# A change to a kernel

A Trainium2 kernel in raw Bass. Each change is traced through the code before it is run; then its result is given, and at the end why.

## The inputs

From the reference program:

~~~python
kernel_name = 'mk_rec_standalone_d1_rec_r8_6c65bb'
~~~

The reference program's inputs, by name, type and shape:

~~~text
r_dense_x: float32 [512, 13]
r_cat_idx: int32 [512, 26]
L0_rec_emb_table: float32 [26, 12500, 128]
L0_rec_Wd1: float32 [13, 512]
L0_rec_bd1: float32 [512]
L0_rec_Wd2: float32 [512, 256]
L0_rec_bd2: float32 [256]
L0_rec_Wdf: float32 [256, 128]
L0_rec_bdf: float32 [128]
L0_rec_Wt1: float32 [479, 1024]
L0_rec_bt1: float32 [1024]
L0_rec_Wt2: float32 [1024, 1024]
L0_rec_bt2: float32 [1024]
L0_rec_Wt3: float32 [1024, 512]
L0_rec_bt3: float32 [512]
L0_rec_Wt4: float32 [512, 256]
L0_rec_bt4: float32 [256]
L0_rec_Wo: float32 [256, 1]
L0_rec_bo: float32 [1]
~~~

## The kernel

This version passes the check below.

~~~python
import concourse.bass as bass
from concourse import mybir
from contextlib import ExitStack
F32 = mybir.dt.float32
F32R = mybir.dt.float32r
I32 = mybir.dt.int32
U32 = mybir.dt.uint32
ALU = mybir.AluOpType
ACT = mybir.ActivationFunctionType
P = 128
N_CAT, N_CONT, E, VOCAB = 26, 13, 128, 12500
BATCH = 512
TILES = BATCH // P
NZ = N_CAT + 1
HALF = NZ // 2
PAIRS = NZ * HALF
PAIR_CHUNKS = 3
IC = NZ // PAIR_CHUNKS
PC = IC * HALF
Q = 4
GROUPS = P // Q
ROUND = 8
ROUNDS = GROUPS // ROUND
ZG = 4
Z_GROUPS = [(f, min(ZG, N_CAT - f)) for f in range(0, N_CAT, ZG)]
NG = len(Z_GROUPS)
BOT = [N_CONT, 512, 256, E]
TOP = [PAIRS + E, 1024, 1024, 512, 256]
M1, M2, M3 = (n // P for n in TOP[1:4])
HALF2 = TOP[2] // 2
STAGES = 4
SPLIT_LOADS = M1 + M2 // 2
COLS = {}
_at = 0
for _name, _n in (("bd1", 4), ("bd2", 2), ("bdf", 1), ("bt1", M1), ("bt2", M2), ("bt3", M3), ("bo", 1)):
    COLS[_name] = _at
    _at += _n
N_SMALL = _at
def at_least(engine, sem, n):
    if n > 0:
        engine.wait_ge(sem, n)
def build(nc, x_t, cat_idx, emb, small, rows4, wd1, wd2, wdf, wt1, wt2, wt3, wt4, out):
    ctx = ExitStack()
    with ctx:
        def sb(name, shape, dt=F32, where=ctx):
            return where.enter_context(nc.sbuf_tensor(name, shape, dt))
        def pb(name, shape, dt=F32):
            return ctx.enter_context(nc.psum_tensor(name, shape, dt))
        def sem(name):
            return ctx.enter_context(nc.semaphore(name))
        w1 = sb("w1", [P, 4, TOP[1]])
        w2h = sb("w2h", [P, M1, TOP[2]], F32R)
        w2l = sb("w2l", [P, M1, TOP[2]], F32R)
        w3h = sb("w3h", [P, M2, TOP[3]], F32R)
        w3l = sb("w3l", [P, M2, TOP[3]], F32R)
        w4 = sb("w4", [P, M3, TOP[4]])
        sm = sb("sm", [P, N_SMALL])
        b4_wo = sb("b4_wo", [P, 2, TOP[4]])
        rows = [sb(f"rows{h}", [P, N_CAT, E]) for h in range(2)]
        zt = sb("zt", [P, GROUPS, Q, 32])
        s_ij = sb("s_ij", [P, NZ, GROUPS])
        xb = sb("xb", [P, NZ + HALF, 32])
        xp = sb("xp", [P, NZ, HALF])
        xt = sb("xt", [P, PAIR_CHUNKS, P])
        dense_t = sb("dense_t", [P, BATCH])
        ident = sb("ident", [P, P])
        idx = sb("idx", [P, TILES, N_CAT], I32)
        idx_neg = sb("idx_neg", [P, TILES, N_CAT], I32)
        idx_clip = sb("idx_clip", [P, TILES, N_CAT], I32)
        idx_wrap = sb("idx_wrap", [P, TILES, N_CAT], I32)
        row_of = sb("row_of", [P, TILES, N_CAT], I32)
        base = sb("base", [P, TILES, N_CAT], I32)
        act = sb("act", [P, 4, P])
        a3 = sb("a3", [P, M3, P])
        z4 = sb("z4", [P, 2, TOP[4]])
        logits = sb("logits", [P, TILES])
        probs = sb("probs", [P, TILES])
        with ExitStack() as early:
            xc = sb("xc", [N_CONT, BATCH], where=early)
            wd1_sb = sb("wd1_sb", [N_CONT, BOT[1]], where=early)
            wd2_sb = sb("wd2_sb", [P, 4, BOT[2]], where=early)
            wdf_sb = sb("wdf_sb", [P, 2, BOT[3]], where=early)
            h1 = sb("h1", [P, 4, BATCH], where=early)
            h2 = sb("h2", [P, 2, BATCH], where=early)
            stage01 = sb("stage01", [P, 1, 1024], where=early)
        a1h = sb("a1h", [P, M1, P], F32R)
        a1l = sb("a1l", [P, M1, P], F32R)
        a2h = sb("a2h", [P, M2, P], F32R)
        a2l = sb("a2l", [P, M2, P], F32R)
        raw = sb("raw", [P, 2, HALF2])
        stage = [rows[1][:, 8 * i:8 * i + 8, :].rearrange("p f e -> p (f e)") for i in range(3)]
        stage += [stage01[:, i, :] for i in range(1)]
        tp = pb("tp", [P, 2, 512])
        gp = pb("gp", [P, 4, 512])
        mp = pb("mp", [P, 2, 512])
        idx_in = sem("idx_in")
        small_in = sem("small_in")
        bottom_in = sem("bottom_in")
        wd2_in = sem("wd2_in")
        w1_in = sem("w1_in")
        w4_in = sem("w4_in")
        stage_in = [sem(f"stage_in{i}") for i in range(STAGES)]
        base_made = sem("base_made")
        ident_made = sem("ident_made")
        zt_zeroed = sem("zt_zeroed")
        idx_step = sem("idx_step")
        gathered = [[sem(f"gathered{h}_{g}") for g in range(NG)] for h in range(2)]
        bot_ready = sem("bot_ready")
        bot_out = sem("bot_out")
        w_hi = sem("w_hi")
        w_lo = sem("w_lo")
        ft_ready = sem("ft_ready")
        zt_act = sem("zt_act")
        zt_dve = sem("zt_dve")
        gram_ready = sem("gram_ready")
        ex_act = sem("ex_act")
        ex_dve = sem("ex_dve")
        xb_ready = sem("xb_ready")
        xp_ready = sem("xp_ready")
        pairs_ready = sem("pairs_ready")
        xt_ready = sem("xt_ready")
        l1_ready = sem("l1_ready")
        l1_out = sem("l1_out")
        a_hi = sem("a_hi")
        a_lo = sem("a_lo")
        l2_ready = sem("l2_ready")
        l3_ready = sem("l3_ready")
        raw_ready = sem("raw_ready")
        turned = sem("turned")
        relu_act = sem("relu_act")
        relu_dve = sem("relu_dve")
        a3_ready = sem("a3_ready")
        l4_ready = sem("l4_ready")
        z4_ready = sem("z4_ready")
        logits_ready = sem("logits_ready")
        probs_ready = sem("probs_ready")
        out_done = sem("out_done")
        table = emb.rearrange("c v e -> (c v) e")
        def stage_view(n):
            return stage[n % STAGES]
        def w_hi_of(n):
            return w2h[:, n, :] if n < M1 else w3h[:, 2 * (n - M1):2 * (n - M1) + 2, :].rearrange("p k n -> p (k n)")
        def w_lo_of(n):
            return w2l[:, n, :] if n < M1 else w3l[:, 2 * (n - M1):2 * (n - M1) + 2, :].rearrange("p k n -> p (k n)")
        def bias(name, m):
            return sm[:, COLS[name] + m:COLS[name] + m + 1]
        block = ctx.enter_context(nc.Block())
        @block.sync
        def _(sp):
            sp.dma_start(idx[:], cat_idx.rearrange("(t p) c -> p t c", p=P)).then_inc(idx_in, 16)
            sp.dma_start(xc[:], x_t).then_inc(bottom_in, 16)
            sp.dma_start(wd1_sb[:], wd1).then_inc(bottom_in, 16)
            sp.dma_start(sm[:], small).then_inc(small_in, 16)
            sp.dma_start(wd2_sb[:], wd2.rearrange("(k p) n -> p k n", p=P)).then_inc(wd2_in, 16)
            sp.dma_start(wdf_sb[:], wdf.rearrange("(k p) n -> p k n", p=P)).then_inc(wd2_in, 16)
            sp.dma_start(b4_wo[:].rearrange("p a n -> p (a n)"),
                         bass.AP(tensor=rows4.tensor, offset=rows4.offset, ap=[[0, P], [1, 2 * TOP[4]]])).then_inc(small_in, 16)
            def load_stage(n):
                at_least(sp, w_lo, n - STAGES + 1)
                if n < M1:
                    src, dst = wt2[n * P:(n + 1) * P, :], stage_view(n)
                else:
                    k = 2 * (n - M1)
                    src = wt3[k * P:(k + 2) * P, :].rearrange("(k p) n -> p k n", p=P)
                    dst = stage_view(n).rearrange("p (k n) -> p k n", k=2)
                sp.dma_start(dst, src).then_inc(stage_in[n % STAGES], 16)
            for n in range(SPLIT_LOADS):
                load_stage(n)
            for c in range(PAIR_CHUNKS):
                sp.dma_start(w1[0:PC, c, :], wt1[c * PC:(c + 1) * PC, :]).then_inc(w1_in, 16)
            sp.dma_start(w1[:, 3, :], wt1[PAIRS:PAIRS + E, :]).then_inc(w1_in, 16)
            sp.dma_start(w4[:], wt4.rearrange("(k p) n -> p k n", p=P)).then_inc(w4_in, 16)
            for t in range(TILES):
                sp.wait_ge(probs_ready, t + 1)
                sp.dma_start(out[t * P:(t + 1) * P, :], probs[:, t:t + 1]).then_inc(out_done, 16)
            sp.wait_ge(out_done, 16 * TILES)
        @block.gpsimd
        def _(pool):
            pool.iota(base[:], pattern=[[0, TILES], [VOCAB, N_CAT]], base=0, channel_multiplier=0).then_inc(base_made, 1)
            pool.memset(ident[:], 0.0).then_inc(ident_made, 1)
            pool.wait_ge(ident_made, 1)
            pool.affine_select(out=ident[:], in_=ident[:], compare_op=ALU.not_equal, fill=1.0, base=0,
                               pattern=[[-1, P]], channel_multiplier=1).then_inc(ident_made, 1)
            pool.wait_ge(idx_step, 4)
            for t in range(TILES):
                if t == 1:
                    pool.wait_ge(w_lo, SPLIT_LOADS)
                at_least(pool, ft_ready, NG * (t - 1))
                for g, (f0, nf) in enumerate(Z_GROUPS):
                    for f in range(f0, f0 + nf):
                        pool.indirect_dma_start(
                            out=rows[t % 2][:, f, :], out_offset=None, in_=table,
                            in_offset=bass.IndirectOffsetOnAxis(ap=row_of[:, t, f:f + 1].bitcast(U32), axis=0),
                        ).then_inc(gathered[t % 2][g], 16)
        @block.tensor
        def _(pe):
            pe.wait_ge(bottom_in, 32)
            n = 0
            for m in range(4):
                at_least(pe, bot_out, n - 1)
                pe.matmul(mp[:, n % 2, :], wd1_sb[:, m * P:(m + 1) * P], xc[:], start=True, stop=True).then_inc(bot_ready, 1)
                n += 1
            pe.wait_ge(wd2_in, 32)
            for m in range(2):
                at_least(pe, bot_out, n - 1)
                for k in range(4):
                    if m == 0:
                        pe.wait_ge(bot_out, k + 1)
                    last = pe.matmul(mp[:, n % 2, :], wd2_sb[:, k, m * P:(m + 1) * P], h1[:, k, :], start=(k == 0), stop=(k == 3))
                last.then_inc(bot_ready, 1)
                n += 1
            for k in range(2):
                pe.wait_ge(bot_out, 4 + k + 1)
                last = pe.matmul(mp[:, n % 2, :], wdf_sb[:, k, :], h2[:, k, :], start=(k == 0), stop=(k == 1))
            last.then_inc(bot_ready, 1)
            pe.wait_ge(ident_made, 2)
            def transpose_features(t):
                for g, (f0, nf) in enumerate(Z_GROUPS):
                    pe.wait_ge(gathered[t % 2][g], 16 * nf * (t // 2 + 1))
                    if g < 4:
                        at_least(pe, ex_act, ROUNDS * t)
                        at_least(pe, ex_dve, ROUNDS * t)
                    elif g % 2 == 0:
                        pe.wait_ge(zt_act, 4 * t + g // 2 - 1)
                    else:
                        pe.wait_ge(zt_dve, 4 * t + g // 2)
                    for f in range(nf):
                        last = pe.transpose(gp[:, g % 4, f * P:(f + 1) * P], rows[t % 2][:, f0 + f, :], ident[:])
                    last.then_inc(ft_ready, 1)
            def gram(t):
                pe.wait_ge(zt_act, 4 * t + 4)
                pe.wait_ge(zt_dve, 4 * t + 4)
                for r in range(ROUNDS):
                    if r >= 2:
                        pe.wait_ge(ex_act, ROUNDS * t + r - 1)
                        pe.wait_ge(ex_dve, ROUNDS * t + r - 1)
                    for k in range(ROUND):
                        g = ROUND * r + k
                        bank = 2 * (r % 2) + k // 4
                        last = pe.matmul(gp[:, bank, Q * NZ * (k % 4):Q * NZ * (k % 4 + 1)],
                                         zt[:, g, :, :].rearrange("p q f -> p (q f)"), zt[:, g, :, 0:NZ], start=True, stop=True)
                    last.then_inc(gram_ready, 1)
            def transpose_pairs(t):
                pe.wait_ge(xp_ready, t + 1)
                for c in range(PAIR_CHUNKS):
                    src = xp[:, IC * c:IC * (c + 1), :].rearrange("p i d -> p (i d)")
                    last = pe.transpose(tp[0:PC, 0, c * P:(c + 1) * P], src, ident[:])
                last.then_inc(pairs_ready, 1)
            def layer_1(t):
                if t == 0:
                    pe.wait_ge(w1_in, 64)
                for m in range(M1):
                    cols = slice(m * P, (m + 1) * P)
                    if m == 1:
                        at_least(pe, z4_ready, t)
                    if m >= 2:
                        pe.wait_ge(l1_out, M1 * t + m - 1)
                    pe.matmul(mp[:, m % 2, 0:P], w1[:, 3, cols], dense_t[:, t * P:(t + 1) * P], start=True, stop=False)
                    if m == 0:
                        pe.wait_ge(xt_ready, t + 1)
                    for k in range(PAIR_CHUNKS):
                        last = pe.matmul(mp[:, m % 2, 0:P], w1[0:PC, k, cols], xt[0:PC, k, :], start=False, stop=(k == PAIR_CHUNKS - 1))
                    last.then_inc(l1_ready, 1)
            def product(o, ah, al, wh, wl, k, n, cols):
                pe.matmul(o, al[:, k, :], wh[:, k, cols], start=(k == 0), stop=False)
                pe.matmul(o, ah[:, k, :], wl[:, k, cols], start=False, stop=False)
                return pe.matmul(o, ah[:, k, :], wh[:, k, cols], start=False, stop=(k == n - 1))
            def turn(t, h):
                pe.wait_ge(raw_ready, 3 * t + h + 1)
                if h == 1:
                    pe.wait_ge(relu_act, 4 * t + 2)
                    pe.wait_ge(relu_dve, 4 * t + 2)
                if h == 2:
                    pe.wait_ge(relu_act, 4 * t + 4)
                for c in range(4):
                    o = tp[:, c // 2, (c % 2) * P:(c % 2 + 1) * P] if h < 2 else tp[:, 0, c * P:(c + 1) * P]
                    last = pe.transpose(o, raw[:, h % 2, c * P:(c + 1) * P], ident[:])
                last.then_inc(turned, 1)
            def layers_2_3(t):
                if t == 0:
                    pe.wait_ge(w_lo, M1)
                for h in range(2):
                    pe.wait_ge(l1_out, M1 * t + 7 + h)
                    for k in range(M1):
                        if h == 0 and k % 2 == 0:
                            pe.wait_ge(a_lo, 8 * t + k // 2 + 1)
                        if h == 1 and k == 4:
                            turn(t, 0)
                        last = product(mp[:, h, :], a1h, a1l, w2h, w2l, k, M1, slice(h * HALF2, (h + 1) * HALF2))
                    last.then_inc(l2_ready, 1)
                if t == 0:
                    pe.wait_ge(w_lo, SPLIT_LOADS)
                for k in range(M2):
                    if k == 4:
                        turn(t, 1)
                    if k % 2 == 0:
                        pe.wait_ge(a_lo, 8 * t + 4 + k // 2 + 1)
                    last = product(mp[:, 0, :], a2h, a2l, w3h, w3l, k, M2, slice(0, TOP[3]))
                last.then_inc(l3_ready, 1)
            def layer_4(t):
                turn(t, 2)
                pe.wait_ge(raw_ready, 3 * t + 2)
                if t == 0:
                    pe.wait_ge(w4_in, 16)
                for k in range(M3):
                    pe.wait_ge(a3_ready, M3 * t + k + 1)
                    last = pe.matmul(mp[:, 1, 0:TOP[4]], a3[:, k, :], w4[:, k, :], start=(k == 0), stop=(k == M3 - 1))
                last.then_inc(l4_ready, 1)
            transpose_features(0)
            gram(0)
            for t in range(TILES):
                transpose_pairs(t)
                layer_1(t)
                layers_2_3(t)
                if t + 1 < TILES:
                    transpose_features(t + 1)
                    gram(t + 1)
                layer_4(t)
        def extract(copy, r, q):
            b = 2 * (r % 2)
            src = gp[32 * q:32 * q + 32, b:b + 2, 0:4 * Q * NZ].rearrange("p k (g c) -> p k g c", g=4)[:, :, :, NZ * q:NZ * (q + 1)]
            dst = s_ij[32 * q:32 * q + 32, :, ROUND * r:ROUND * (r + 1)].rearrange("p j (k g) -> p k g j", k=2)
            return copy(dst, src)
        def evacuate_features(copy, g):
            f0, nf = Z_GROUPS[g]
            return copy(zt[:, :, :, f0:f0 + nf].rearrange("p g q f -> p f q g"),
                        gp[:, g % 4, 0:nf * P].rearrange("p (f q g) -> p f q g", f=nf, q=Q))
        @block.scalar
        def _(sc):
            def split_hi(n):
                sc.wait_ge(stage_in[n % STAGES], 16 * (n // STAGES + 1))
                sc.copy(w_hi_of(n), stage_view(n)).then_inc(w_hi, 1)
            sc.wait_ge(small_in, 32)
            n_split = 0
            for n in range(7):
                name, dst = (("bd1", h1[:, n, :]) if n < 4 else ("bd2", h2[:, n - 4, :]) if n < 6 else ("bdf", dense_t[:]))
                sc.wait_ge(bot_ready, n + 1)
                sc.activation(dst, mp[:, n % 2, :], ACT.Relu, bias=bias(name, n if n < 4 else n - 4 if n < 6 else 0)).then_inc(bot_out, 1)
                if n >= 2:
                    split_hi(n_split)
                    n_split += 1
            def features_and_gram(t):
                for g in range(0, NG, 2):
                    sc.wait_ge(ft_ready, NG * t + g + 1)
                    evacuate_features(sc.copy, g).then_inc(zt_act, 1)
                    if t == 0 and g == 0:
                        for n in range(n_split, SPLIT_LOADS):
                            split_hi(n)
                at_least(sc, xb_ready, 2 * t)
                for r in range(ROUNDS):
                    sc.wait_ge(gram_ready, ROUNDS * t + r + 1)
                    extract(sc.copy, r, 0)
                    extract(sc.copy, r, 1).then_inc(ex_act, 1)
            sc.wait_ge(zt_zeroed, 1)
            features_and_gram(0)
            for t in range(TILES):
                for m in range(M1):
                    sc.wait_ge(l1_ready, M1 * t + m + 1)
                    at_least(sc, a_lo, 8 * t + m // 2 - 1)
                    sc.activation(act[:, m % 4, :], mp[:, m % 2, 0:P], ACT.Relu, bias=bias("bt1", m)).then_inc(l1_out, 1)
                for h in range(2):
                    sc.wait_ge(l2_ready, 2 * t + h + 1)
                    sc.copy(raw[:, h, :], mp[:, h, :]).then_inc(raw_ready, 1)
                    sc.wait_ge(turned, 3 * t + h + 1)
                    sc.wait_ge(a_lo, 8 * t + 4 + 2 * h)
                    for c in range(2):
                        sc.activation(act[:, c, :], tp[:, 0, c * P:(c + 1) * P], ACT.Relu, bias=bias("bt2", 4 * h + c)).then_inc(relu_act, 1)
                sc.wait_ge(l3_ready, t + 1)
                sc.copy(raw[:, 0, :], mp[:, 0, :]).then_inc(raw_ready, 1)
                if t + 1 < TILES:
                    features_and_gram(t + 1)
                sc.wait_ge(turned, 3 * t + 3)
                for c in range(M3):
                    sc.activation(a3[:, c, :], tp[:, 0, c * P:(c + 1) * P], ACT.Relu, bias=bias("bt3", c)).then_inc(a3_ready, 1)
                sc.wait_ge(logits_ready, t + 1)
                sc.activation(probs[:, t:t + 1], logits[:, t:t + 1], ACT.Sigmoid, bias=bias("bo", 0)).then_inc(probs_ready, 1)
        @block.vector
        def _(ve):
            ve.wait_ge(idx_in, 16)
            ve.tensor_scalar(idx_clip[:], idx[:], float(-VOCAB), float(VOCAB - 1), ALU.max, ALU.min).then_inc(idx_step, 1)
            ve.wait_ge(idx_step, 1)
            ve.tensor_scalar(idx_neg[:], idx_clip[:], 0.0, float(VOCAB), ALU.is_lt, ALU.mult).then_inc(idx_step, 1)
            ve.wait_ge(idx_step, 2)
            ve.tensor_tensor(idx_wrap[:], idx_clip[:], idx_neg[:], ALU.add).then_inc(idx_step, 1)
            ve.wait_ge(idx_step, 3)
            ve.wait_ge(base_made, 1)
            ve.tensor_tensor(row_of[:], idx_wrap[:], base[:], ALU.add).then_inc(idx_step, 1)
            ve.memset(zt[:, :, :, NZ:32], 0.0).then_inc(zt_zeroed, 1)
            def split_lo(n):
                ve.wait_ge(w_hi, n + 1)
                ve.tensor_tensor(w_lo_of(n), stage_view(n), w_hi_of(n).bitcast(F32), ALU.subtract).then_inc(w_lo, 1)
            for n in range(4):
                split_lo(n)
            ve.wait_ge(small_in, 32)
            ve.wait_ge(bot_out, 7)
            def last_layer(t):
                ve.wait_ge(l4_ready, t + 1)
                ve.tensor_tensor(z4[:, 0, :], mp[:, 1, 0:TOP[4]], b4_wo[:, 0, :], ALU.add).then_inc(z4_ready, 1)
                ve.wait_ge(z4_ready, t + 1)
                ve.scalar_tensor_tensor(out=z4[:, 1, :], in0=z4[:, 0, :], scalar=0.0, in1=b4_wo[:, 1, :], op0=ALU.max,
                                        op1=ALU.mult, accum_out=logits[:, t:t + 1]).then_inc(logits_ready, 1)
            def features_and_gram(t):
                at_least(ve, gram_ready, ROUNDS * t)
                ve.tensor_copy(zt[:, :, :, N_CAT].rearrange("p g q -> p q g"),
                               dense_t[:, t * P:(t + 1) * P].rearrange("p (q g) -> p q g", q=Q)).then_inc(zt_dve, 1)
                for g in range(1, NG, 2):
                    ve.wait_ge(ft_ready, NG * t + g + 1)
                    evacuate_features(ve.tensor_copy, g).then_inc(zt_dve, 1)
                    if t == 0 and g == 1:
                        for n in range(4, SPLIT_LOADS):
                            split_lo(n)
                for r in range(ROUNDS):
                    ve.wait_ge(gram_ready, ROUNDS * t + r + 1)
                    extract(ve.tensor_copy, r, 2)
                    extract(ve.tensor_copy, r, 3).then_inc(ex_dve, 1)
                ve.wait_ge(ex_act, ROUNDS * (t + 1))
                ve.wait_ge(ex_dve, ROUNDS * (t + 1))
                ve.transpose(xb[:, 0:NZ, :].rearrange("p j i -> p (j i)"), s_ij[:].rearrange("p j g -> p (j g)")).then_inc(xb_ready, 1)
                ve.transpose(xb[:, NZ:NZ + HALF, :].rearrange("p j i -> p (j i)"), s_ij[:, 0:HALF, :].rearrange("p j g -> p (j g)")).then_inc(xb_ready, 1)
                ve.wait_ge(xb_ready, 2 * (t + 1))
                flat = xb[:].rearrange("p j i -> p (j i)")
                diagonals = bass.AP(tensor=flat.tensor, offset=flat.offset + 32, ap=[list(flat.ap[0]), [33, NZ], [32, HALF]])
                ve.tensor_copy(xp[:], diagonals).then_inc(xp_ready, 1)
            def split(t, n, ah, al, k, src):
                ve.tensor_copy(ah[:, k:k + 2, :], src).then_inc(a_hi, 1)
                ve.wait_ge(a_hi, 8 * t + n + 1)
                ve.tensor_tensor(al[:, k:k + 2, :], src, ah[:, k:k + 2, :].bitcast(F32), ALU.subtract).then_inc(a_lo, 1)
            features_and_gram(0)
            for t in range(TILES):
                ve.wait_ge(pairs_ready, t + 1)
                ve.tensor_copy(xt[0:PC, :, :], tp[0:PC, 0, 0:PAIR_CHUNKS * P].rearrange("p (c b) -> p c b", c=PAIR_CHUNKS)).then_inc(xt_ready, 1)
                if t >= 1:
                    last_layer(t - 1)
                for n in range(M1 // 2):
                    ve.wait_ge(l1_out, M1 * t + 2 * n + 2)
                    split(t, n, a1h, a1l, 2 * n, act[:, 2 * (n % 2):2 * (n % 2) + 2, :])
                for h in range(2):
                    ve.wait_ge(turned, 3 * t + h + 1)
                    for c in range(2):
                        ve.tensor_scalar(act[:, 2 + c, :], tp[:, 1, c * P:(c + 1) * P], bias("bt2", 4 * h + 2 + c), 0.0,
                                         ALU.add, ALU.max).then_inc(relu_dve, 1)
                    ve.wait_ge(relu_act, 4 * t + 2 * h + 2)
                    split(t, 4 + 2 * h, a2h, a2l, 4 * h, act[:, 0:2, :])
                    ve.wait_ge(relu_dve, 4 * t + 2 * h + 2)
                    split(t, 5 + 2 * h, a2h, a2l, 4 * h + 2, act[:, 2:4, :])
                if t + 1 < TILES:
                    features_and_gram(t + 1)
            last_layer(TILES - 1)
def pair_rows():
    rows = []
    for i in range(NZ):
        for d in range(1, HALF + 1):
            lo, hi = sorted((i, (i + d) % NZ))
            rows.append(lo * (2 * NZ - lo - 1) // 2 + hi - lo - 1)
    return rows
def kernel(**inputs):
    import numpy as np
    import concourse.bacc as bacc
    from concourse.bass_utils import run_bass_kernel_spmd as run
    a = {k.replace("L0_rec_", ""): np.asarray(v) for k, v in inputs.items()}
    small = np.concatenate([np.broadcast_to(a[n], (P, 1)) if n == "bo" else a[n].reshape(-1, P).T for n in COLS], axis=1)
    order = pair_rows() + list(range(PAIRS, PAIRS + E))
    laid_out = {
        "x_t": a["r_dense_x"].T, "cat_idx": a["r_cat_idx"], "emb": a["emb_table"], "small": small,
        "rows4": np.concatenate([a["bt4"].reshape(1, -1), a["Wo"].reshape(1, -1)], axis=1), "wd1": a["Wd1"], "wd2": a["Wd2"], "wdf": a["Wdf"],
        "wt1": a["Wt1"][order], "wt2": a["Wt2"], "wt3": a["Wt3"], "wt4": a["Wt4"],
    }
    nc = bacc.Bacc("TRN2", target_bir_lowering=False, num_devices=1)
    arrays, args = {}, []
    for name, x in laid_out.items():
        x = np.ascontiguousarray(x)
        arrays[f"in_{name}"] = x
        args.append(nc.dram_tensor(f"in_{name}", x.shape, mybir.dt.from_np(x.dtype), kind="ExternalInput").ap())
    args.append(nc.dram_tensor("out_0", (BATCH, 1), F32, kind="ExternalOutput").ap())
    build(nc, *args)
    r = run(nc, [arrays], core_ids=[0])
    return r.results[0]["out_0"]
~~~

## The check

Each version is built for the chip and then run in the instruction-level simulator with its race detector on. The run must end, and the outputs must be finite and agree with the reference within bounds. A version can fail by a data race, a semaphore race, a deadlock, NaN or inf, wrong values, a read of memory that it has not written, or a refusal by the build. The simulator fills memory that was never written with NaN and refuses most reads of bytes that still belong to an earlier tile.

## Change 1, to the kernel above

~~~diff
--- before.py
+++ after.py
@@ -19,6 +19,7 @@
 PC = IC * HALF
 Q = 4
 GROUPS = P // Q
+GRAM_M = 32 * (Q - 1) + NZ
 ROUND = 8
 ROUNDS = GROUPS // ROUND
 ZG = 4
@@ -28,6 +29,7 @@
 TOP = [PAIRS + E, 1024, 1024, 512, 256]
 M1, M2, M3 = (n // P for n in TOP[1:4])
 HALF2 = TOP[2] // 2
+FEATURE_SLOTS = 42
 STAGES = 4
 SPLIT_LOADS = M1 + M2 // 2
 COLS = {}
@@ -144,6 +146,17 @@
             return w2l[:, n, :] if n < M1 else w3l[:, 2 * (n - M1):2 * (n - M1) + 2, :].rearrange("p k n -> p (k n)")
         def bias(name, m):
             return sm[:, COLS[name] + m:COLS[name] + m + 1]
+        def l1_bank(m):
+            return mp[:, m % 6, 0:P] if m % 6 < 2 else gp[:, m % 6 - 2, 0:P]
+        def extract(copy, r, q):
+            b = 2 * (r % 2)
+            src = gp[32 * q:32 * q + NZ, b:b + 2, 0:4 * Q * NZ].rearrange("p k (g c) -> p k g c", g=4)[:, :, :, NZ * q:NZ * (q + 1)]
+            dst = s_ij[32 * q:32 * q + NZ, :, ROUND * r:ROUND * (r + 1)].rearrange("p j (k g) -> p k g j", k=2)
+            return copy(dst, src)
+        def evacuate_features(copy, g):
+            f0, nf = Z_GROUPS[g]
+            return copy(zt[:, :, :, f0:f0 + nf].rearrange("p g q f -> p f q g"),
+                        gp[:, g % 4, 0:nf * P].rearrange("p (f q g) -> p f q g", f=nf, q=Q))
         block = ctx.enter_context(nc.Block())
         @block.sync
         def _(sp):
@@ -214,19 +227,17 @@
                 last = pe.matmul(mp[:, n % 2, :], wdf_sb[:, k, :], h2[:, k, :], start=(k == 0), stop=(k == 1))
             last.then_inc(bot_ready, 1)
             pe.wait_ge(ident_made, 2)
-            def transpose_features(t):
-                for g, (f0, nf) in enumerate(Z_GROUPS):
-                    pe.wait_ge(gathered[t % 2][g], 16 * nf * (t // 2 + 1))
-                    if g < 4:
-                        at_least(pe, ex_act, ROUNDS * t)
-                        at_least(pe, ex_dve, ROUNDS * t)
-                    elif g % 2 == 0:
+            def transpose_feature(t, f):
+                g, n = f // ZG, f % ZG
+                if n == 0:
+                    pe.wait_ge(gathered[t % 2][g], 16 * Z_GROUPS[g][1] * (t // 2 + 1))
+                    if g >= 4 and g % 2 == 0:
                         pe.wait_ge(zt_act, 4 * t + g // 2 - 1)
-                    else:
+                    elif g >= 4:
                         pe.wait_ge(zt_dve, 4 * t + g // 2)
-                    for f in range(nf):
-                        last = pe.transpose(gp[:, g % 4, f * P:(f + 1) * P], rows[t % 2][:, f0 + f, :], ident[:])
-                    last.then_inc(ft_ready, 1)
+                turned_feature = pe.transpose(gp[:, g % 4, n * P:(n + 1) * P], rows[t % 2][:, f, :], ident[:])
+                if n == Z_GROUPS[g][1] - 1:
+                    turned_feature.then_inc(ft_ready, 1)
             def gram(t):
                 pe.wait_ge(zt_act, 4 * t + 4)
                 pe.wait_ge(zt_dve, 4 * t + 4)
@@ -237,8 +248,8 @@
                     for k in range(ROUND):
                         g = ROUND * r + k
                         bank = 2 * (r % 2) + k // 4
-                        last = pe.matmul(gp[:, bank, Q * NZ * (k % 4):Q * NZ * (k % 4 + 1)],
-                                         zt[:, g, :, :].rearrange("p q f -> p (q f)"), zt[:, g, :, 0:NZ], start=True, stop=True)
+                        last = pe.matmul(gp[0:GRAM_M, bank, Q * NZ * (k % 4):Q * NZ * (k % 4 + 1)],
+                                         zt[:, g, :, :].rearrange("p q f -> p (q f)")[:, 0:GRAM_M], zt[:, g, :, 0:NZ], start=True, stop=True)
                     last.then_inc(gram_ready, 1)
             def transpose_pairs(t):
                 pe.wait_ge(xp_ready, t + 1)
@@ -246,27 +257,33 @@
                     src = xp[:, IC * c:IC * (c + 1), :].rearrange("p i d -> p (i d)")
                     last = pe.transpose(tp[0:PC, 0, c * P:(c + 1) * P], src, ident[:])
                 last.then_inc(pairs_ready, 1)
+            def layer_1_dense(t, m):
+                if m in (4, 5):
+                    pe.wait_ge(ex_act, ROUNDS * (t + 1))
+                    pe.wait_ge(ex_dve, ROUNDS * (t + 1))
+                if m >= 6:
+                    pe.wait_ge(l1_out, M1 * t + m - 5)
+                pe.matmul(l1_bank(m), w1[:, 3, m * P:(m + 1) * P], dense_t[:, t * P:(t + 1) * P], start=True, stop=False)
             def layer_1(t):
-                if t == 0:
-                    pe.wait_ge(w1_in, 64)
                 for m in range(M1):
-                    cols = slice(m * P, (m + 1) * P)
-                    if m == 1:
-                        at_least(pe, z4_ready, t)
-                    if m >= 2:
-                        pe.wait_ge(l1_out, M1 * t + m - 1)
-                    pe.matmul(mp[:, m % 2, 0:P], w1[:, 3, cols], dense_t[:, t * P:(t + 1) * P], start=True, stop=False)
-                    if m == 0:
-                        pe.wait_ge(xt_ready, t + 1)
+                    if m >= 6:
+                        layer_1_dense(t, m)
                     for k in range(PAIR_CHUNKS):
-                        last = pe.matmul(mp[:, m % 2, 0:P], w1[0:PC, k, cols], xt[0:PC, k, :], start=False, stop=(k == PAIR_CHUNKS - 1))
+                        last = pe.matmul(l1_bank(m), w1[0:PC, k, m * P:(m + 1) * P], xt[0:PC, k, :], start=False, stop=(k == PAIR_CHUNKS - 1))
                     last.then_inc(l1_ready, 1)
-            def product(o, ah, al, wh, wl, k, n, cols):
+            def product(o, ah, al, wh, wl, k, n, cols, between):
                 pe.matmul(o, al[:, k, :], wh[:, k, cols], start=(k == 0), stop=False)
+                between()
                 pe.matmul(o, ah[:, k, :], wl[:, k, cols], start=False, stop=False)
-                return pe.matmul(o, ah[:, k, :], wh[:, k, cols], start=False, stop=(k == n - 1))
+                between()
+                last = pe.matmul(o, ah[:, k, :], wh[:, k, cols], start=False, stop=(k == n - 1))
+                if k < n - 1:
+                    between()
+                return last
             def turn(t, h):
                 pe.wait_ge(raw_ready, 3 * t + h + 1)
+                if h == 0:
+                    at_least(pe, z4_ready, t)
                 if h == 1:
                     pe.wait_ge(relu_act, 4 * t + 2)
                     pe.wait_ge(relu_dve, 4 * t + 2)
@@ -277,6 +294,14 @@
                     last = pe.transpose(o, raw[:, h % 2, c * P:(c + 1) * P], ident[:])
                 last.then_inc(turned, 1)
             def layers_2_3(t):
+                slots = [0]
+                def nothing():
+                    pass
+                def next_feature():
+                    slots[0] += 1
+                    f = slots[0] * N_CAT // FEATURE_SLOTS
+                    if t + 1 < TILES and f <= N_CAT and f > (slots[0] - 1) * N_CAT // FEATURE_SLOTS:
+                        transpose_feature(t + 1, f - 1)
                 if t == 0:
                     pe.wait_ge(w_lo, M1)
                 for h in range(2):
@@ -286,45 +311,43 @@
                             pe.wait_ge(a_lo, 8 * t + k // 2 + 1)
                         if h == 1 and k == 4:
                             turn(t, 0)
-                        last = product(mp[:, h, :], a1h, a1l, w2h, w2l, k, M1, slice(h * HALF2, (h + 1) * HALF2))
+                        last = product(mp[:, h, :], a1h, a1l, w2h, w2l, k, M1, slice(h * HALF2, (h + 1) * HALF2),
+                                       next_feature if h else nothing)
                     last.then_inc(l2_ready, 1)
                 if t == 0:
                     pe.wait_ge(w_lo, SPLIT_LOADS)
                 for k in range(M2):
-                    if k == 4:
+                    if k == 2:
                         turn(t, 1)
                     if k % 2 == 0:
                         pe.wait_ge(a_lo, 8 * t + 4 + k // 2 + 1)
-                    last = product(mp[:, 0, :], a2h, a2l, w3h, w3l, k, M2, slice(0, TOP[3]))
+                    last = product(mp[:, 0, :], a2h, a2l, w3h, w3l, k, M2, slice(0, TOP[3]), next_feature)
                 last.then_inc(l3_ready, 1)
             def layer_4(t):
-                turn(t, 2)
-                pe.wait_ge(raw_ready, 3 * t + 2)
                 if t == 0:
                     pe.wait_ge(w4_in, 16)
                 for k in range(M3):
                     pe.wait_ge(a3_ready, M3 * t + k + 1)
-                    last = pe.matmul(mp[:, 1, 0:TOP[4]], a3[:, k, :], w4[:, k, :], start=(k == 0), stop=(k == M3 - 1))
+                    last = pe.matmul(tp[:, 1, 0:TOP[4]], a3[:, k, :], w4[:, k, :], start=(k == 0), stop=(k == M3 - 1))
                 last.then_inc(l4_ready, 1)
-            transpose_features(0)
+            for f in range(N_CAT):
+                transpose_feature(0, f)
             gram(0)
             for t in range(TILES):
+                if t == 0:
+                    pe.wait_ge(w1_in, 64)
+                for m in range(4):
+                    layer_1_dense(t, m)
                 transpose_pairs(t)
+                for m in range(4, 6):
+                    layer_1_dense(t, m)
+                pe.wait_ge(xt_ready, t + 1)
                 layer_1(t)
                 layers_2_3(t)
+                turn(t, 2)
                 if t + 1 < TILES:
-                    transpose_features(t + 1)
                     gram(t + 1)
                 layer_4(t)
-        def extract(copy, r, q):
-            b = 2 * (r % 2)
-            src = gp[32 * q:32 * q + 32, b:b + 2, 0:4 * Q * NZ].rearrange("p k (g c) -> p k g c", g=4)[:, :, :, NZ * q:NZ * (q + 1)]
-            dst = s_ij[32 * q:32 * q + 32, :, ROUND * r:ROUND * (r + 1)].rearrange("p j (k g) -> p k g j", k=2)
-            return copy(dst, src)
-        def evacuate_features(copy, g):
-            f0, nf = Z_GROUPS[g]
-            return copy(zt[:, :, :, f0:f0 + nf].rearrange("p g q f -> p f q g"),
-                        gp[:, g % 4, 0:nf * P].rearrange("p (f q g) -> p f q g", f=nf, q=Q))
         @block.scalar
         def _(sc):
             def split_hi(n):
@@ -339,39 +362,49 @@
                 if n >= 2:
                     split_hi(n_split)
                     n_split += 1
-            def features_and_gram(t):
-                for g in range(0, NG, 2):
-                    sc.wait_ge(ft_ready, NG * t + g + 1)
-                    evacuate_features(sc.copy, g).then_inc(zt_act, 1)
-                    if t == 0 and g == 0:
-                        for n in range(n_split, SPLIT_LOADS):
-                            split_hi(n)
+            def features(t, g):
+                sc.wait_ge(ft_ready, NG * t + g + 1)
+                evacuate_features(sc.copy, g).then_inc(zt_act, 1)
+            def gram(t):
                 at_least(sc, xb_ready, 2 * t)
                 for r in range(ROUNDS):
                     sc.wait_ge(gram_ready, ROUNDS * t + r + 1)
                     extract(sc.copy, r, 0)
                     extract(sc.copy, r, 1).then_inc(ex_act, 1)
-            sc.wait_ge(zt_zeroed, 1)
-            features_and_gram(0)
+            sc.wait_ge(zt_zeroed, 2)
+            for g in range(0, NG, 2):
+                features(0, g)
+                if g == 0:
+                    for n in range(n_split, SPLIT_LOADS):
+                        split_hi(n)
+            gram(0)
             for t in range(TILES):
+                more = t + 1 < TILES
                 for m in range(M1):
                     sc.wait_ge(l1_ready, M1 * t + m + 1)
                     at_least(sc, a_lo, 8 * t + m // 2 - 1)
-                    sc.activation(act[:, m % 4, :], mp[:, m % 2, 0:P], ACT.Relu, bias=bias("bt1", m)).then_inc(l1_out, 1)
+                    sc.activation(act[:, m % 4, :], l1_bank(m), ACT.Relu, bias=bias("bt1", m)).then_inc(l1_out, 1)
                 for h in range(2):
                     sc.wait_ge(l2_ready, 2 * t + h + 1)
                     sc.copy(raw[:, h, :], mp[:, h, :]).then_inc(raw_ready, 1)
+                    if more and h == 0:
+                        features(t + 1, 0)
                     sc.wait_ge(turned, 3 * t + h + 1)
                     sc.wait_ge(a_lo, 8 * t + 4 + 2 * h)
                     for c in range(2):
                         sc.activation(act[:, c, :], tp[:, 0, c * P:(c + 1) * P], ACT.Relu, bias=bias("bt2", 4 * h + c)).then_inc(relu_act, 1)
+                    if more and h == 0:
+                        features(t + 1, 2)
+                if more:
+                    features(t + 1, 4)
+                    features(t + 1, 6)
                 sc.wait_ge(l3_ready, t + 1)
                 sc.copy(raw[:, 0, :], mp[:, 0, :]).then_inc(raw_ready, 1)
-                if t + 1 < TILES:
-                    features_and_gram(t + 1)
                 sc.wait_ge(turned, 3 * t + 3)
                 for c in range(M3):
                     sc.activation(a3[:, c, :], tp[:, 0, c * P:(c + 1) * P], ACT.Relu, bias=bias("bt3", c)).then_inc(a3_ready, 1)
+                if more:
+                    gram(t + 1)
                 sc.wait_ge(logits_ready, t + 1)
                 sc.activation(probs[:, t:t + 1], logits[:, t:t + 1], ACT.Sigmoid, bias=bias("bo", 0)).then_inc(probs_ready, 1)
         @block.vector
@@ -385,6 +418,7 @@
             ve.wait_ge(idx_step, 3)
             ve.wait_ge(base_made, 1)
             ve.tensor_tensor(row_of[:], idx_wrap[:], base[:], ALU.add).then_inc(idx_step, 1)
+            ve.memset(s_ij[:], 0.0).then_inc(zt_zeroed, 1)
             ve.memset(zt[:, :, :, NZ:32], 0.0).then_inc(zt_zeroed, 1)
             def split_lo(n):
                 ve.wait_ge(w_hi, n + 1)
@@ -395,20 +429,18 @@
             ve.wait_ge(bot_out, 7)
             def last_layer(t):
                 ve.wait_ge(l4_ready, t + 1)
-                ve.tensor_tensor(z4[:, 0, :], mp[:, 1, 0:TOP[4]], b4_wo[:, 0, :], ALU.add).then_inc(z4_ready, 1)
+                ve.tensor_tensor(z4[:, 0, :], tp[:, 1, 0:TOP[4]], b4_wo[:, 0, :], ALU.add).then_inc(z4_ready, 1)
                 ve.wait_ge(z4_ready, t + 1)
                 ve.scalar_tensor_tensor(out=z4[:, 1, :], in0=z4[:, 0, :], scalar=0.0, in1=b4_wo[:, 1, :], op0=ALU.max,
                                         op1=ALU.mult, accum_out=logits[:, t:t + 1]).then_inc(logits_ready, 1)
-            def features_and_gram(t):
+            def dense_feature(t):
                 at_least(ve, gram_ready, ROUNDS * t)
                 ve.tensor_copy(zt[:, :, :, N_CAT].rearrange("p g q -> p q g"),
                                dense_t[:, t * P:(t + 1) * P].rearrange("p (q g) -> p q g", q=Q)).then_inc(zt_dve, 1)
-                for g in range(1, NG, 2):
-                    ve.wait_ge(ft_ready, NG * t + g + 1)
-                    evacuate_features(ve.tensor_copy, g).then_inc(zt_dve, 1)
-                    if t == 0 and g == 1:
-                        for n in range(4, SPLIT_LOADS):
-                            split_lo(n)
+            def features(t, g):
+                ve.wait_ge(ft_ready, NG * t + g + 1)
+                evacuate_features(ve.tensor_copy, g).then_inc(zt_dve, 1)
+            def gram(t):
                 for r in range(ROUNDS):
                     ve.wait_ge(gram_ready, ROUNDS * t + r + 1)
                     extract(ve.tensor_copy, r, 2)
@@ -425,12 +457,21 @@
                 ve.tensor_copy(ah[:, k:k + 2, :], src).then_inc(a_hi, 1)
                 ve.wait_ge(a_hi, 8 * t + n + 1)
                 ve.tensor_tensor(al[:, k:k + 2, :], src, ah[:, k:k + 2, :].bitcast(F32), ALU.subtract).then_inc(a_lo, 1)
-            features_and_gram(0)
+            dense_feature(0)
+            features(0, 1)
+            for n in range(4, SPLIT_LOADS):
+                split_lo(n)
+            features(0, 3)
+            features(0, 5)
+            gram(0)
             for t in range(TILES):
+                more = t + 1 < TILES
                 ve.wait_ge(pairs_ready, t + 1)
                 ve.tensor_copy(xt[0:PC, :, :], tp[0:PC, 0, 0:PAIR_CHUNKS * P].rearrange("p (c b) -> p c b", c=PAIR_CHUNKS)).then_inc(xt_ready, 1)
                 if t >= 1:
                     last_layer(t - 1)
+                if more:
+                    dense_feature(t + 1)
                 for n in range(M1 // 2):
                     ve.wait_ge(l1_out, M1 * t + 2 * n + 2)
                     split(t, n, a1h, a1l, 2 * n, act[:, 2 * (n % 2):2 * (n % 2) + 2, :])
@@ -443,8 +484,12 @@
                     split(t, 4 + 2 * h, a2h, a2l, 4 * h, act[:, 0:2, :])
                     ve.wait_ge(relu_dve, 4 * t + 2 * h + 2)
                     split(t, 5 + 2 * h, a2h, a2l, 4 * h + 2, act[:, 2:4, :])
-                if t + 1 < TILES:
-                    features_and_gram(t + 1)
+                    if more and h == 0:
+                        features(t + 1, 1)
+                if more:
+                    features(t + 1, 3)
+                    features(t + 1, 5)
+                    gram(t + 1)
             last_layer(TILES - 1)
 def pair_rows():
     rows = []
~~~

### Trace

1. The diff, in order.
 - GRAM_M = 32*3 + 27 = 123, and FEATURE_SLOTS = 42.
 - `l1_bank(m)` maps m = 0..7 to mp0, mp1, gp0, gp1, gp2, gp3, mp0, mp1. `extract` now uses 27 partitions per quadrant.
 - `transpose_feature(t, f)` replaces the loop over groups. The `ex_act`/`ex_dve` waits for g < 4 are removed.
 - The gram matmul has M = 123.
 - Layer 1 is split into `layer_1_dense` and the pair products. Its z4_ready wait moves to `turn(t, 0)`.
 - `product` gains a `between` callback. `turn(t, 1)` moves to k == 2, and `turn(t, 2)` comes ahead of gram(t+1).
 - Layer 4 writes tp bank 1, and `last_layer` reads it there.
 - ACT and DVE streams are interleaved by feature group. A memset of s_ij is added, and zt_zeroed is awaited at 2.

2. Gram shapes. Outputs cover partitions 0..122. Extract reads 32q..32q+26, ending at 122 for q = 3, so it stays inside. The DVE transpose reads all 128 partitions of s_ij. Rows 27..31 of each quadrant now come from `ve.memset(s_ij[:], 0.0)`. Is that ordered before the extracts? ACT has `sc.wait_ge(zt_zeroed, 2)`. DVE extracts wait on gram_ready, which follows zt_act, which follows that wait. It holds.

3. Slots. h == 1 gives 7*3 + 2 = 23 calls, and layer 3 gives another 23, 46 in all. f = slots*26//42 reaches 26 at call 42. Call 43 gives 26 again, and 44 gives 27, refused by `f <= N_CAT`. All 26 features are issued once each. There are no missing ft_ready increments.

4. Could the interleaving deadlock?
 - Group 0 ends at f = 4, call 7, in k = 2 of h = 1, ahead of `turn(t, 0)` at k = 4. ACT can thus finish features(t+1, 0) before waiting on `turned`.
 - Group 2 ends at feature 12, call 20, still in h = 1.
 - Group 4 starts at feature 17, call 28, in layer 3 k = 1. It needs zt_act 4(t+1)+1, given by features(t+1, 0).
 - Group 5 starts at feature 21, call 34, in k = 3, needing zt_dve 4(t+1)+2: the dense feature plus group 1. DVE issues group 1 after its h = 0 splits.
 - Group 6 starts at call 41 and needs zt_act 4(t+1)+2, from group 2. No cycle appears.

5. Removed ex waits for g < 4. Feature transposes for t+1 write gp0..gp3 in h = 1, after `pe.wait_ge(l1_out, M1 * t + 7 + h)` = 8t+8. All layer-1 reads of gp are complete by then, and the ex waits for m = 4, 5 already passed at 4(t+1). Closed for the transposes.

6. mp banks.
 - Layer 1 m = 6 waits l1_out 8t+1 and m = 7 waits 8t+2, their previous readers.
 - Layer 2 writes mp0 after l1_out 8t+7 and mp1 after 8t+8.
 - Layer 3 writes mp0 after `turn(t, 0)` waited raw_ready 3t+1.
 - Next-tile m = 0, 1 follow `turn(t, 2)`, whose raw_ready 3t+3 covers both copies.
 - At t = 0, the bottom reads are covered through zt_dve, which follows `ve.wait_ge(bot_out, 7)`.

7. tp bank 1. Layer 4 follows `a_lo` 8t+8, which follows the DVE reads of tp1. The next write there, `turn(t+1, 0)`, waits z4_ready t+1. For tp bank 0, transpose_pairs(t+1) waits xp_ready. That follows ex_act of gram(t+1), which ACT runs after the a3 activations that read tp0. Ordered.

8. gp banks in `layer_1_dense`, the remaining place. Gram rounds r = 0..3 use banks {0,1}, {2,3}, {0,1}, {2,3}. The waits inside are `pe.wait_ge(ex_act, ROUNDS * t + r - 1)`. For t = 0 these are 1 at r = 2 and 2 at r = 3. After gram(0), PE knows only that rounds 0 and 1 are extracted. Round 2 refilled gp0 and gp1, and its extraction gives ex value 3.

9. After gram(0), PE runs `for m in range(4): layer_1_dense(t, m)`. m = 0, 1 write mp. m = 2 writes gp0 columns 0:128 and m = 3 writes gp1 columns 0:128. The guard is `if m in (4, 5)`, so neither waits on ex. Could `pe.wait_ge(w1_in, 64)` order them? It counts DMAs by SP. SP's last stage wait is w_lo 8, and DVE increments w_lo before gram(0). That says nothing about extraction.

10. Does another wait close it? `transpose_pairs(t)` waits xp_ready, which implies all extractions, but it stands after the m = 0..3 loop. The old code issued transpose_pairs before layer 1 and kept layer 1 in mp.

11. The readers. Round 2 has b = 0, and `gp[32*q:32*q+NZ, b:b+2, 0:432]` is read by ACT for q = 0, 1 and by DVE for q = 2, 3. The dense matmul writes partitions 0..127, columns 0..127, of the same banks: the same bytes, and the same bank and quadrants. The Trainium skill's PSUM page says two engines in one bank × quadrant at once raise a collision and that hardware does not arbitrate.

12. Later tiles. For t = 1, ex is known at 6 after gram(1) while round 2 ends at 7. Layer_4(0) waits a3_ready, but ACT gives those increments before its gram(1), so they do not order extraction. The gap recurs for t = 1, 2 and 3.

13. For contrast, m = 4, 5 write gp2 and gp3 after ex ≥ 4(t+1), so they are properly guarded.

14. Weighing. Shapes, slot counts, handshakes, tp and mp close. The open fault is dense matmuls m = 2, 3 overwriting gp0/gp1 with no wait for extraction of gram round 2, first at t = 0. It is a missing ordering edge on every tile, so the race detector should report it. Wrong values would be only a consequence. The forecast is a data race in PSUM.

Verdict before the run: it fails with a data race (chance of passing: 5 in 100).

### Result

The version failed with a data race.

~~~text
PsumBankConflict: PSUM bank conflict (core 0): PE WRITE(gp) and the earlier Activation READ(gp) both use PSUM bank 2, partitions 0-31, and nothing orders them: the earlier instruction is Activation instruction #28 and engine PE is only synchronized with Activation instructions through #27.
Prior Instruction I-1410 : ACT TensorCopy wait:S[gram_ready]>=3 out=[dt.float32@s_ij_set+16:[[864, 27], [1, 8], [32, 27]]] in=[dt.float32@gp_set:[[2048, 27], [512, 2], [108, 4], [1, 27]]] 
Current Instruction I-523 :  PE Matmult out=[dt.float32@gp_set:[[2048, 128], [1, 128]]] in=[dt.float32@dense_t_set:[[512, 128], [1, 128]], dt.float32@w1_set+3328:[[4096, 128], [1, 128]]] start_tensor_calc=True stop_tensor_calc=False tile_size=(128, 128) tile_position=(0, 0) 
~~~

## Trying a fix

Steps 8 and 9 found this fault. The message's ACT read, waiting `gram_ready` >= 3, is round 2's extraction; Matmult I-523 is the m = 2 dense product into gp0, its bank 2. Both m = 2 and m = 3 need `ex_act` and `ex_dve` at `ROUNDS * t + 3`.

~~~diff
--- before.py
+++ after.py
@@ -259,4 +259,7 @@
                 last.then_inc(pairs_ready, 1)
             def layer_1_dense(t, m):
+                if m in (2, 3):
+                    pe.wait_ge(ex_act, ROUNDS * t + 3)
+                    pe.wait_ge(ex_dve, ROUNDS * t + 3)
                 if m in (4, 5):
                     pe.wait_ge(ex_act, ROUNDS * (t + 1))
~~~

Value 4t + 3 on both semaphores means all four quadrants of round 2 have left gp0 and gp1, so the m = 2 and m = 3 products overwrite finished reads on every tile. ACT and DVE reach those increments after waits on gram rounds that PE has already issued, so no cycle arises. Banks gp2 and gp3 keep their stronger wait. The remaining risk is another ordering fault hidden behind the first, though tp, mp, rows and the activation buffers recount as ordered. Chance of passing: 88 in 100.

The patched version failed with a data race.

~~~text
RaceCondition: Single-core race (core 0)
WRITE(act) without proper synchronization with prior op READ(act) which is DVE instruction #49, but this WRITE is only synchronized with DVE instructions through #48.
Prior Instruction I-1764 : DVE TensorTensor wait:S[a_hi]>=6 out=[dt.float32r@a2l_set+256:[[1024, 128], [1, 256]]] in=[dt.float32@act_set+256:[[512, 128], [1, 256]], dt.float32@a2h_set+256:[[1024, 128], [1, 256]]] op=AluOpType.subtract  update:S[a_lo]++1
Current Instruction I-1768 : DVE TensorScalarPtr wait:S[turned]>=2 out=[dt.float32@act_set+256:[[512, 128], [1, 128]]] in=[dt.float32@tp_set+512:[[1024, 128], [1, 128]], dt.float32@sm_set+21:[[28, 128], [1, 1]], 0] op0=AluOpType.add reverse0=False op1=AluOpType.max reverse1=False apply_transpose=False is_tensor_scalar_addr=False is_scalar_tensor_tensor=False is_tensor_tensor_scan=False negate_second_output=False  update:S[relu_dve]++1
~~~

### A second try, on top of the first

The gp conflict is gone; the first cause stood, and a second fault of change 1 now shows. The prior op, DVE I-1764, is the subtract of `split(t, 5, ...)` at t = 0: it reads `act[:, 2:4, :]` and raises `a_lo` to 6. The current op, DVE I-1768, waits `turned` >= 2 and overwrites `act[:, 2, :]` for h = 1. With `turn(t, 1)` at k == 4, PE had waited `a_lo` >= 8t + 6 at k == 2, so `turned` implied that read was finished. The change put the turn at k == 2, ahead of that wait, when PE knows only 8t + 5. DVE itself must wait for `a_lo` at 8t + 4 + 2h, as ACT already does before its half of `act`. This keeps the earlier turn; h = 0 gets 8t + 4 by the same line.

~~~diff
--- before.py
+++ after.py
@@ -481,4 +481,5 @@
                 for h in range(2):
                     ve.wait_ge(turned, 3 * t + h + 1)
+                    ve.wait_ge(a_lo, 8 * t + 4 + 2 * h)
                     for c in range(2):
                         ve.tensor_scalar(act[:, 2 + c, :], tp[:, 1, c * P:(c + 1) * P], bias("bt2", 4 * h + 2 + c), 0.0,
~~~

At h = 1 the wait counts `a_lo` up to 8t + 6, the increment of the very subtract that reads `act[:, 2:4, :]`, so the overwrite follows it. DVE has already issued every increment it waits for and its later ones come after the wait, so neither a deadlock nor a semaphore race arises. The moved turn's tp and raw buffers keep their waits. The remaining risk lies in later tiles that neither run may have reached. Chance of passing: 87 in 100.

The patched version passed the check.

The pass confirms both waits together for all four tiles in the simulator; the patched version was not run on a chip. The patch cures both faults and keeps the earlier turn. The wait repeated at m = 3 and the DVE wait at h = 0 repeat order already there. The first forecast's "the activation buffers recount as ordered" was false: `turned` did not cover the read of `act[:, 2:4, :]` by `split(t, 5, ...)`. The second try's "DVE itself must wait" is too strict: by the code, a wait of PE for `a_lo` at 8t + 6 ahead of `turn(t, 1)` would order the overwrite too, but that was not run.

## Why change 1 failed

The rule for gp is from the Trainium skill's PSUM page: two engines in one bank × quadrant need a semaphore between them. Before the change, layer 1 stayed in `mp` and came after `transpose_pairs(t)`, whose `xp_ready` wait implies that every round was extracted. On a chip an overlap raises `PSUM_COLLISION` and spoils the read, and an earlier write destroys Gram values. Whether the timing meets there is not run.

The Trainium skill's VectorE page gives only part of the rule for `act`: program order on that engine is not a data fence, and a read directly after a write, with nothing between them, needs a semaphore. The race detector asks the same of a write after a read. A wait on another engine's semaphore orders the two only if that engine had waited for the read, directly or through a chain of other waits, before it raised the semaphore. Moving `turn(t, 1)` ahead of a wait on `a_lo` therefore changed what `turned` proves, though neither DVE line was edited. For `act` the run shows a breach of the detector's rule between two instructions of one in-order engine; it does not show wrong values on a chip.

The trace in hindsight. The forecast was right for the first fault. Step 8 established that PE knows only ex value 2 after `gram(0)`, and step 9 put m = 2 and m = 3 on gp0 and gp1 without a wait. Step 10 excluded `xp_ready`, which comes too late.

No step follows `act` through the move of `turn(t, 1)`. Step 8 was therefore false in calling `layer_1_dense` the remaining place, and so was step 14 in saying that the handshakes close and in naming the gp conflict as the only open fault. The second run showed a race on `act`.

The first result settles the ACT side of the m = 2 conflict at t = 0. The DVE readers, m = 3 and the later tiles in steps 11 and 12 rest on the code, since the message names only the first pair. The pass of the patched version shows them ordered, but not that each would have been reported without the waits.

To carry over. When a matmul is hoisted ahead of a wait and moved into PSUM banks that another phase still drains, compute the semaphore value PE has already waited for and compare it with the value of the last reader of each target bank. A ping-pong loop's own waits leave its last two rounds unconfirmed. When a signal is moved ahead of a wait, list the buffers whose reuse relied on that signal carrying the wait, those of the same engine included.
